# A change to a kernel

A Trainium2 kernel in raw Bass. Each change is traced through the code before it is run; then its result is given, and at the end why.

## The inputs

The reference program's inputs, by name, type and shape:

~~~text
L0_attn_x: float32 [8, 512, 128]
L0_attn_Wq: float32 [128, 128]
L0_attn_bq: float32 [128]
L0_attn_Wk: float32 [128, 128]
L0_attn_bk: float32 [128]
L0_attn_Wv: float32 [128, 128]
L0_attn_bv: float32 [128]
L0_attn_Wo: float32 [128, 128]
L0_attn_bo: float32 [128]
L0_ffn_Wg: float32 [128, 16]
L0_ffn_bg: float32 [16]
L0_ffn_W1: float32 [16, 128, 512]
L0_ffn_b1: float32 [16, 512]
L0_ffn_W2: float32 [16, 512, 128]
L0_ffn_b2: float32 [16, 128]
L1_attn_W_qkv: float32 [384, 128]
L1_ffn_Wq: float32 [128, 128]
L1_ffn_bq: float32 [128]
L1_ffn_Wk: float32 [128, 128]
L1_ffn_bk: float32 [128]
L1_ffn_Wv: float32 [128, 128]
L1_ffn_bv: float32 [128]
L1_ffn_Wo: float32 [128, 128]
L1_ffn_bo: float32 [128]
L1_ffn_router_w: float32 [128, 1]
L1_ffn_router_b: float32 [1]
L1_ffn_W1: float32 [4, 128, 512]
L1_ffn_b1: float32 [4, 512]
L1_ffn_W2: float32 [4, 512, 128]
L1_ffn_b2: float32 [4, 128]
L1_ffn_ln1_g: float32 [128]
L1_ffn_ln1_b: float32 [128]
L1_ffn_ln2_g: float32 [128]
L1_ffn_ln2_b: float32 [128]
~~~

## The kernel

This version passes the check below. Parts that the changes do not touch are left out, as marked.

~~~python
from contextlib import ExitStack
import concourse.bass as bass
from concourse import mybir
ALU = mybir.AluOpType
ACT = mybir.ActivationFunctionType
AX = mybir.AxisListType.X
F32 = mybir.dt.float32
F16 = mybir.dt.float16
I32 = mybir.dt.int32
ds = bass.ds
P = 128
B = 8
S = 512
D = 128
N = B * S
T = S // P
NT = N // P
H = 512
HC = H // P
E0 = 16
CAP = N // E0
E1 = 4
# ... lines 23 to 28 stand in the diff
REGION = N + PAIR
ROWS1 = 3 * REGION + U1 * PAIR
FILLS = 18
NH = 16
DH = D // NH
G = 4
EPS = 1e-5
SCALE_H = float(DH) ** -0.5
WP = H + HC * D + HC + D
WCOL = {}
at = 0
for name, width in (("ident", D), ("q0", D), ("k0", D), ("bq0", 1),
                    ("v0", D), ("o0", D), ("g0", E0), ("q1", D), ("k1", D), ("v1", D), ("qh", D), ("kh", D), ("vh", D),
                    ("oh", D), ("gauss", S), ("bk0", 1), ("bv0", 1), ("bvh", 1)):
    WCOL[name] = (at, at + width)
    at += width
WTOT = at
WFIRST = WCOL["bq0"][1]
RCOL = {}
at = 0
for name, width in (("bo0", D), ("bg0", T * E0), ("rev0", E0), ("boh", D), ("g1", D), ("b1", D),
                    ("g2", D), ("b2", D), ("rw", D), ("bqh", D), ("bkh", D), ("rb", 1), ("iota", P), ("iota256", U1), ("tile", NT), ("place", 1)):
# ... lines 51 to 53 left out
CCOL = {"ident": 0, "tri": D, "ones": 2 * D}
CTOT = 3 * D
VPAD = 16
def build(nc, x_in, w_in, r_in, c_in, pack0_in, pack1_in, out):
    slots0 = nc.dram_tensor("slots0", (N, D), F32).ap()
    y0 = nc.dram_tensor("expert_rows0", (N, D), F32).ap()
    slots1 = nc.dram_tensor("slots1", (ROWS1, RW), F32).ap()
    ctx = ExitStack()
    with ctx:
        def sb(name, shape, dt=F32):
            return ctx.enter_context(nc.sbuf_tensor(name, shape, dt))
# ... lines 65 to 67 left out
        bank = [psum[:, i * 512:(i + 1) * 512] for i in range(8)]
# ... lines 69 to 71 left out
        x_rows = sb("x_rows", [P, NT, RW])
# ... lines 73 to 79 left out
        def W(name):
            return w_all[:, WCOL[name][0]:WCOL[name][1]]
        def R(name):
            return r_all[:, RCOL[name][0]:RCOL[name][1]]
        def C(name):
            return c_all[:, CCOL[name]:CCOL[name] + D]
        def xt(i, of=x_all):
            return x_rows[:, i, of:of + D]
        def x4(i, of=x_all):
            return x_rows[:, i * T:(i + 1) * T, of:of + D]
        def bank3(i, a, b):
            return bank[i][:, 0:a * b].rearrange("p (a b) -> p a b", a=a)
        def bcast(ap, n):
            return ap.unsqueeze(2).broadcast_to([P, ap.shape[1], n])
# ... lines 94 to 101 left out
        xn = sb("xn", [P, T, D])
# ... lines 103 to 120 left out
        held = sb("held", [P, 2 * T, E1])
        oh = sb("oh", [P, NT, E0], F16)
        one = {n: sb("r_" + n, [P, NT]) for n in
               ("lmax", "lsum", "ginv", "gate", "best", "pos", "late", "at", "col", "key", "keyf", "gt",
                "ef")}
        oni = {n: sb("ri_" + n, [P, NT], I32) for n in ("key", "floor", "e")}
        shared = sb("shared", [P, 4 * 4 * S])
        ptm = shared[:, :].rearrange("p (r j n) -> p r j n", r=4, j=4)
        wx = shared[:, 0:NX * WP].rearrange("p (s w) -> p s w", s=NX)
        otm = sb("otm", [P, 2, S])
        toti = sb("toti", [P, E1], I32)
        pairs = sb("pairs", [P, E1])
        starts = sb("starts", [P, E1])
        which = sb("which", [P, 3, U1])
        esum = sb("esum", [P, U1])
        e_of = sb("e_of", [P, U1], I32)
        off_of = sb("off_of", [P, U1], I32)
# ... lines 138 to 144 stand in the diff
        yo = sb("yo", [P, NX, 2, D])
# ... lines 146 to 152 stand in the diff
        ve1 = sb("ve1", [P, 2, 2])
        rs1 = sb("rs1", [P, 2, 2])
        qrows = sb("qrows", [P, 2, G, T, D], F16)
        krows = sb("krows", [P, G, T, D], F16)
        ks = sb("ks", [P, 2, G, T, P], F16)
        qs1 = sb("qs1", [P, 2, G, T, P], F16)
        qs2 = sb("qs2", [P, 2, S], F16)
        vh = sb("vh", [P, 2, VPAD + T * NH * 32])
        rch = sb("rch", [P, T, NH])
        ath = sb("ath", [P, T, D])
        atT = sb("atT", [P, 2, PAIR])
        def by_group(ap, t):
            return ap.rearrange("p (g t c) -> p g t c", g=G, t=T)[:, :, t, :]
        class Signals(dict):
            def __init__(self, phase):
                self.phase = phase
            def __missing__(self, name):
# ... lines 170 to 174 left out
        ready = sem("constants_set")
# ... lines 176 to 188 left out
        GL = Signals("gate0")
        X0 = Signals("exp0")
        X1 = Signals("exp1")
        F = Signals("norm1")
# ... lines 193 to 199 left out
        def normalised(p, s, b, dst, mean, var_e, r):
            nc.gpsimd.tensor_tensor(dst, x4(b), mean.broadcast_to([P, T, D]), ALU.subtract)
            lines["gpsimd"](nc.gpsimd.tensor_tensor(r, var_e, neg_half[:, 0:T], ALU.pow))
            nc.gpsimd.tensor_tensor(dst, dst, bcast(r, D), ALU.mult).then_inc(s["xn"], 1)
        def attn_sp(sp, s, src, behind=lambda: None):
            def body(it, first, last):
                if not first:
                    sp.wait_ge(s["x_loaded"], 16 * it)
                sp.dma_start(x4(it), src[ds(it * S, S), :].rearrange("(t p) d -> p t d", p=P)
# ... lines 209 to 217 left out
        def one_head_pe(pe, s, layer, out_product):
            gated = out_product
            def gate_turn(b):
                pe.wait_ge(GL["xn"], b + 1)
                for t in range(T):
                    ins = nc.tensor.transpose(bank[3][:, t * P:(t + 1) * P], xt(b * T + t, s_all), W("ident"))
                ins.then_inc(GL["xT_ps"], 1)
            def gate_logits(b):
                pe.wait_ge(GL["xT"], b + 1)
                for t in range(T):
                    ins = nc.tensor.matmul(bank[3][:, t * E0:(t + 1) * E0], xgT[:, b % 2, t * P:(t + 1) * P], W("g0"),
                                           start=True, stop=True)
                ins.then_inc(GL["lg_ps"], 1)
            def gate_ranks(b):
# ... lines 232 to 236 left out
                for t in range(T - 1):
                    nc.tensor.matmul(ranks[:, t + 1:, :], C("ones"),
                                     oh[:, b * T + t, :].unsqueeze(1).broadcast_to([P, T - 1 - t, E0]),
                                     start=False, stop=False, skip_group_check=True)
                ins = nc.tensor.matmul(ranks, C("ones"), ohs[:, b, :].unsqueeze(1).broadcast_to([P, T, E0]),
                                       start=False, stop=True)
                ins.then_inc(GL["rank_ps"], 1)
            def transposes(it, first):
                pe.wait_ge(s["xn"], it + 1)
# ... lines 246 to 249 left out
                for t in range(T):
                    ins = nc.tensor.transpose(bank[0][:, t * P:(t + 1) * P], xn[:, t, :], W("ident"))
                ins.then_inc(s["xT_ps"], 1)
            def queries_keys(it, start):
# ... lines 254 to 256 left out
                nc.tensor.matmul(bank[1][:, :], W("q0") if gated else wqk[:, :], xnT[:, :], start=True, stop=True
# ... lines 258 to 262 left out
                nc.tensor.matmul(bank[2][:, :], W("k0"), xnT[:, :], start=True, stop=True).then_inc(s["k_ps"], 1)
            def head_turn():
                pe.wait_ge(M["xn"], 1)
                for t in range(T):
                    ins = nc.tensor.transpose(bank[3][:, t * P:(t + 1) * P], xh[:, t, :], W("ident"))
                ins.then_inc(s["hx_ps"], 1)
            def head_product(name):
                pe.wait_ge(s["hx"], 1)
                for t in range(T):
                    ins = nc.tensor.matmul(by_group(bank[3], t), hx[:, t * P:(t + 1) * P], W(name + "h"),
                                           start=True, stop=True)
                ins.then_inc(s["h" + name + "_ps"], 1)
            def values(it):
# ... lines 276 to 281 left out
                rows_of(xnT, wvo[:, :] if gated else W("v" + layer))
# ... lines 283 to 298 left out
            def turn(it, t, early):
# ... lines 300 to 304 left out
                for c in range(T):
                    ins = nc.tensor.transpose(bank[6 + t % 2][:, c * P:(c + 1) * P],
                                              pr[:, t % 2, c * P:(c + 1) * P], W("ident"))
# ... lines 308 to 353 left out
            if gated:
                pe.wait_ge(consts, 48)
                nc.tensor.matmul(bank[7][:, 0:D], W("bvh").broadcast_to([P, P]), W("oh"), start=True, stop=True)
                nc.tensor.matmul(bank[7][:, D:2 * D], W("q1"), W("k1"), start=True, stop=True).then_inc(C1["fold_ps"], 1)
                nc.tensor.matmul(bank[5][:, 0:D], W("v0"), W("o0"), start=True, stop=True)
                nc.tensor.matmul(bank[5][:, D:2 * D], W("bv0").broadcast_to([P, P]), W("o0"), start=True, stop=True
# ... lines 360 to 373 left out
        def one_head_act(act, s, bq, bv):
            gated = bv is not None
            def gate_turned(b):
                act.wait_ge(GL["xT_ps"], b + 1)
# ... lines 378 to 383 left out
            def x_copy(it, start=False):
                act.wait_ge(s["xT_ps"], it + 1)
# ... lines 386 to 388 left out
            def q_copy(it):
                act.wait_ge(s["q_ps"], it + 1)
                nc.scalar.activation(qT[:, :], bank[1][:, :], ACT.Identity, bias=bq,
                                     scale=1.0 if gated else float(D) ** -0.5).then_inc(s["q"], 1)
# ... lines 393 to 438 left out
        def one_head_dve(v, s, bk, mask):
            gated = mask is not None
            then = lines["vector"]
            def logits(b):
                part = slice(b * T, (b + 1) * T)
                v.wait_ge(GL["lg_ps"], b + 1)
                nc.vector.tensor_tensor(lg[:, b % 2, :, :], bank3(3, T, E0), R("bg0").rearrange("p (t e) -> p t e", t=T),
# ... lines 446 to 450 left out
            def choice(b):
                part = slice(b * T, (b + 1) * T)
                rev = R("rev0").unsqueeze(1).broadcast_to([P, T, E0])
# ... lines 454 to 459 left out
            def place(b):
                part = slice(b * T, (b + 1) * T)
                v.wait_ge(GL["rank_ps"], b + 1)
                nc.vector.tensor_tensor(wide[0][:, b % 2, :, :], ranks, oh[:, part, :], ALU.mult).then_inc(GL["pos"], 1)
                v.wait_ge(GL["pos"], b + 1)
                then(nc.vector.tensor_reduce(one["pos"][:, part], wide[0][:, b % 2, :, :], AX, ALU.add))
                nc.vector.tensor_scalar(one["late"][:, part], one["pos"][:, part], float(CAP), None, ALU.is_ge)
                then(nc.vector.scalar_tensor_tensor(out=one["at"][:, part], in0=one["best"][:, part], scalar=-float(CAP),
                                                    in1=one["pos"][:, part], op0=ALU.mult, op1=ALU.add))
                then(nc.vector.scalar_tensor_tensor(out=one["col"][:, part], in0=one["late"][:, part], scalar=float(PAD),
                                                    in1=one["at"][:, part], op0=ALU.mult, op1=ALU.add))
                nc.vector.tensor_scalar(slot_all[:, part], one["col"][:, part], float(N), None, ALU.add
                                        ).then_inc(GL["slot"], 1)
                then(nc.vector.tensor_reduce(ohsum[:, :], oh[:, part, :].rearrange("p t e -> p e t"), AX, ALU.add))
                nc.vector.tensor_tensor(ohs[:, b + 1, :], ohs[:, b, :], ohsum[:, :], ALU.add).then_inc(GL["ohs"], 1)
                v.wait_ge(GL["ex"], b + 1)
                then(nc.vector.tensor_reduce(one["lsum"][:, part], wide[2][:, b % 2, :, :], AX, ALU.add))
                then(nc.vector.reciprocal(one["ginv"][:, part], one["lsum"][:, part]))
                then(nc.vector.scalar_tensor_tensor(out=one["gate"][:, part], in0=one["late"][:, part], scalar=0.5,
                                                    in1=one["ginv"][:, part], op0=ALU.is_lt, op1=ALU.mult))
# ... lines 480 to 505 left out
            def statistics(it):
# ... lines 507 to 512 left out
                if it >= 2:
                    v.wait_ge(s["xn"], it - 1)
                ln_stats(v, s, it)
            def new_statistics(it):
# ... lines 517 to 523 left out
                if mask is None:
                    v.wait_ge(s["mv2"], it + 1)
                    nc.vector.tensor_copy(mv_all[:, ds(it * T, T), :], mv2[:, :, :]).then_inc(s["mv_all"], 1)
            def body(it, first, more):
# ... lines 528 to 534 left out
                if gated and it >= 3:
                    place(it - 3)
# ... lines 537 to 555 left out
            if not gated:
                v.wait_ge(s["rstd"], 1)
                v.wait_ge(s["stats"], 1)
                for t in range(T):
                    ins = nc.vector.tensor_scalar(xn[:, t, :], xt(t), mv[:, 0, t, 0:1], rstd[:, t:t + 1],
                                                  ALU.subtract, ALU.mult)
                ins.then_inc(s["xn"], 1)
            statistics(1)
            if gated:
# ... lines 565 to 567 left out
                nc.vector.tensor_tensor(R("boh"), bank[7][:, 0:D], R("boh"), ALU.add).then_inc(C1["fold"], 1)
                for k in range(RW - 2 * D):
                    nc.vector.tensor_scalar(x_rows[:, :, 2 * D + k], R("tile"), float(P), R("place"), ALU.mult, ALU.add
                                            ).then_inc(C1["ids"], 1)
                v.wait_ge(A["wvo_ps"], 1)
                nc.vector.tensor_tensor(R("bo0"), bank[5][:, D:2 * D], R("bo0"), ALU.add)
# ... lines 574 to 577 left out
            if gated:
                place(B - 3)
            final(B - 1, 2)
            final(B - 1, 3)
            if gated:
                v.wait_ge(GL["xn"], B - 1)
            new_statistics(B - 1)
            if gated:
# ... lines 586 to 591 left out
                ins.then_inc(GL["xn"], 1)
                logits(B - 2)
                choice(B - 2)
                place(B - 2)
                logits(B - 1)
                choice(B - 1)
                place(B - 1)
        def one_head_pool(p, s, bo, heads_ready=None):
            def norm(it, first):
                p.wait_ge(s["stats"], it + 1)
                if not first:
                    p.wait_ge(s["xT_ps"], it)
                lines["gpsimd"](nc.gpsimd.tensor_tensor(var_eps[:, :], mv[:, it % 2, :, 1], eps[:, 0:T], ALU.add))
                normalised(p, s, it, xn[:, :, :], mv[:, it % 2, :, 0:1], var_eps[:, :], rstd[:, :])
            def gate_rows(b):
                p.wait_ge(s["mv2"], b + 1)
                lines["gpsimd"](nc.gpsimd.tensor_tensor(var2[:, :], mv2[:, :, 1], eps[:, 0:T], ALU.add))
                normalised(p, GL, b, x4(b, s_all), mv2[:, :, 0:1], var2[:, :], rstd2[:, :])
            def dispatch(b):
                p.wait_ge(GL["slot"], b + 1)
                p.wait_ge(GL["fill"], 32)
                for i in range(b * T, (b + 1) * T):
                    nc.gpsimd.indirect_dma_start(
                        out=slots0, out_offset=bass.IndirectOffsetOnAxis(ap=slot_all[:, i:i + 1], axis=0),
                        in_=xt(i, s_all), in_offset=None, bounds_check=N - 1, oob_is_err=False
                    ).then_inc(GL["disp"], 16)
            def collect(b):
                for i in range(b * T, (b + 1) * T):
                    nc.gpsimd.indirect_dma_start(
                        out=xt(i, s_all), out_offset=None, in_=y0,
                        in_offset=bass.IndirectOffsetOnAxis(ap=slot_all[:, i:i + 1], axis=0),
                        bounds_check=N - 1, oob_is_err=False).then_inc(s[f"y{b % 4}"], 16)
# ... lines 624 to 639 left out
            else:
                for it in range(B):
# ... lines 642 to 646 left out
                    nc.gpsimd.tensor_tensor(x4(it), x4(it), bo.unsqueeze(1).broadcast_to([P, T, D]), ALU.add
# ... lines 648 to 658 left out
        def first_sp(sp, s):
            def weights(u):
                sp.dma_start(wx[:, u % NX, :], pack0_in[ds(u, 1), :, :].rearrange("o p w -> (o p) w")
                             ).then_inc(s[f"w{u % NX}"], 16)
            def rows(u):
                sp.dma_start(rg[:, u % NX, :, 0:D], slots0[ds(u * CAP, CAP), :].rearrange("(t p) d -> p t d", p=P)
                             ).then_inc(s[f"g{u % NX}"], 16)
            for u in range(NX):
                weights(u)
            for at in range(0, ROWS1 // P, 2 * NX):
                n = min(2 * NX, ROWS1 // P - at)
                sp.dma_start(slots1.rearrange("(p r) w -> p r w", p=P)[:, at:at + n, :],
                             rg[:, 0:n // 2, :, :].rearrange("p s t w -> p (s t) w")).then_inc(F["fill"], 16)
            sp.wait_ge(F["fill"], 16 * FILLS)
            sp.wait_ge(GL["disp"], 16 * NT)
            for u in range(NX):
                rows(u)
            for u in range(E0):
                sp.wait_ge(s["yo"], u + 1)
                if u + NX < E0:
                    rows(u + NX)
                    weights(u + NX)
                sp.dma_start(y0[ds(u * CAP, CAP), :].rearrange("(t p) d -> p t d", p=P), yo[:, u % NX, :, :]
                             ).then_inc(s[f"st{u % NX}"], 16)
        def first_pe(pe, s):
            def turn(u):
                pe.wait_ge(s[f"g{u % NX}"], 16 * (u // NX + 1))
                for t in range(2):
                    ins = nc.tensor.transpose(bank[4 * (u % 2)][:, t * P:(t + 1) * P], rg[:, u % NX, t, 0:D], W("ident"))
                ins.then_inc(s["xT_ps"], 1)
            def hidden(u):
                pe.wait_ge(s["xT"], u + 1)
                pe.wait_ge(s[f"w{u % NX}"], 16 * (u // NX + 1))
                for c in range(HC):
                    ins = nc.tensor.matmul(bank[4 * (u % 2) + 1 + c // 2][:, (c % 2) * PAIR:(c % 2 + 1) * PAIR],
# ... lines 694 to 696 left out
            def outer(u):
                if u >= 2:
                    pe.wait_ge(s["yo"], u - 1)
# ... lines 700 to 715 left out
        def first_act(act, s):
            def rows_copy(u):
                act.wait_ge(s["xT_ps"], u + 1)
                nc.scalar.copy(exT[:, u % 2, :], bank[4 * (u % 2)][:, 0:PAIR]).then_inc(s["xT"], 1)
            rows_copy(0)
            for u in range(E0):
# ... lines 722 to 724 left out
                for c in range(2):
                    at = H + HC * D + c
                    ins = nc.scalar.activation(hT[:, u % 2, c, :], bank[4 * (u % 2) + 1][:, c * PAIR:(c + 1) * PAIR],
# ... lines 728 to 731 left out
        def first_dve(v, s):
            def relu_half(u):
# ... lines 734 to 736 left out
                for c in range(2, HC):
                    at = H + HC * D + c
                    ins = nc.vector.tensor_scalar(hT[:, u % 2, c, :], bank[4 * (u % 2) + 2][:, (c - 2) * PAIR:(c - 1) * PAIR],
                                                  wx[:, u % NX, at:at + 1], 0.0, ALU.add, ALU.max)
                ins.then_inc(s["hb"], 1)
            def rows(u):
                v.wait_ge(s["y_ps"], u + 1)
                if u >= NX:
                    v.wait_ge(s[f"st{u % NX}"], 16 * (u // NX))
                nc.vector.tensor_tensor(yo[:, u % NX, :, :], bank3(4 * (u % 2) + 3, 2, D),
                                        wx[:, u % NX, WP - D:WP].unsqueeze(1).broadcast_to([P, 2, D]), ALU.add
                                        ).then_inc(s["yo"], 1)
            relu_half(0)
            for u in range(E0):
                if u + 1 < E0:
                    relu_half(u + 1)
                rows(u)
# ... lines 754 to 792 left out
        def round_tiles(r):
            return slice(ROUNDS[r][0] * T, ROUNDS[r][1] * T)
# ... lines 795 to 807 left out
        def heads_pe(pe):
# ... lines 809 to 817 left out
            def score(unit):
# ... lines 819 to 824 left out
                for a in range(2):
                    j = 2 * (p % 2) + a
                    rows = slice(32 * j, 32 * j + 32)
                    ins = nc.tensor.matmul(bank[first + a], qs1[rows, par, g, t, :], ks[rows, par, g, :, :],
                                           start=True, stop=True)
                ins.then_inc(s["s_full"], 1)
            def turned(unit):
# ... lines 832 to 836 left out
                rows = slice(32 * j, 32 * j + 32)
                nc.tensor.matmul(x, ks[rows, n // G % 2, n % G, c, :], qs2[rows, n % 2, :],
                                 start=True, stop=True).then_inc(s["t_full"], 1)
            def mix(m, half):
# ... lines 841 to 847 left out
                part = slice(half * PAIR, (half + 1) * PAIR)
# ... lines 849 to 855 left out
            def do(unit):
# ... lines 857 to 865 left out
                if kind == "xT":
                    pe.wait_ge(s["xn"], b + 1)
                    for t in range(T):
                        ins = nc.tensor.transpose(x[:, t * P:(t + 1) * P], xh[:, t, :], W("ident"))
                elif kind in ("Q", "K"):
                    pe.wait_ge(s["t_free"], T_NO["xT", b, 0] + 1)
                    for t in range(T):
                        ins = nc.tensor.matmul(by_group(x, t), xnT[:, t * P:(t + 1) * P],
                                               W("qh" if kind == "Q" else "kh"), start=True, stop=True)
                elif kind == "V":
                    turned_rows = xnT[:, :] if b else hx
                    for t in range(T):
                        ins = nc.tensor.matmul(x[:, t * D:(t + 1) * D], turned_rows[:, t * P:(t + 1) * P], W("vh"),
                                               start=True, stop=True)
                elif kind == "RK":
                    tiles = round_tiles(b)
                    n = tiles.stop - tiles.start
                    part = x[:, 0:n * E1].rearrange("p (t e) -> p t e", t=n)
                    pe.wait_ge(F["oh"], b + 1)
                    pe.wait_ge(F["ohs"], b + 1)
                    nc.tensor.matmul(part, C("tri"), oh[:, tiles, 0:E1], start=True, stop=False)
                    for t in range(n - 1):
                        nc.tensor.matmul(part[:, t + 1:, :], C("ones"),
                                         oh[:, tiles.start + t, 0:E1].unsqueeze(1).broadcast_to([P, n - 1 - t, E1]),
                                         start=False, stop=False, skip_group_check=True)
                    ins = nc.tensor.matmul(part, C("ones"), ohs[:, b, 0:E1].unsqueeze(1).broadcast_to([P, n, E1]),
# ... lines 892 to 898 left out
                elif kind == "BT":
                    pe.wait_ge(s["otm"], 2 * b + 2)
                    for a in range(2):
                        for half in range(2):
                            at, t = 2 * a + half, 2 * k + a
                            ins = nc.tensor.transpose(x[:, at * P:(at + 1) * P], otm[:, half, t * P:(t + 1) * P],
                                                      W("ident"))
                elif kind == "AT":
                    pe.wait_ge(s["s_free"], S_NO["BT", b, k] + 1)
                    for a in range(2):
                        ins = nc.tensor.transpose(x[:, a * P:(a + 1) * P], ath[:, 2 * k + a, :], W("ident"))
                elif kind == "WO":
                    pe.wait_ge(s["t_free"], T_NO["AT", b, k] + 1)
                    for a in range(2):
                        ins = nc.tensor.matmul(x[:, a * P:(a + 1) * P], atT[:, k, a * P:(a + 1) * P], W("oh"),
# ... lines 914 to 921 left out
        def heads_act(act):
            s = M
            def do(unit):
# ... lines 925 to 949 left out
                elif kind == "AT":
                    ins = nc.scalar.copy(atT[:, k, :], x[:, 0:PAIR])
# ... lines 952 to 957 left out
            def key_sums(b):
                act.wait_ge(F["dot"], b + 1)
# ... lines 960 to 962 left out
                ins.then_inc(F["key"], 1)
# ... lines 964 to 970 left out
        def heads_dve(v):
# ... lines 972 to 977 left out
            def do(unit):
# ... lines 979 to 986 left out
                elif kind == "BT":
# ... lines 988 to 990 left out
                    nc.vector.tensor_tensor(ath[:, 2 * k:2 * k + 2, :].rearrange("p t (h e) -> p t h e", h=NH),
                                            x4d[:, :, :, 0:DH], inv.unsqueeze(3).broadcast_to([P, 2, NH, DH]), ALU.mult
                                            ).then_inc(s["s_free"], 1)
                elif kind == "WO":
                    part = slice(2 * k, 2 * k + 2)
                    nc.vector.tensor_tensor(x4(b, s_all)[:, part, :], x[:, 0:PAIR].rearrange("p (t d) -> p t d", t=2),
                                            x4(b, s_all)[:, part, :], ALU.add).then_inc(s["s_free"], 1)
# ... lines 998 to 1000 left out
                    if k == 1:
                        lines["vector"](ins)
                        if b > 0:
                            v.wait_ge(F["xc"], b)
                        for t in range(T):
                            ins = nc.vector.bn_aggr(mv2[:, t, :], stats2[:, t, :])
                        ins.then_inc(F["mv"], 1)
                elif kind == "RK":
                    place(b, x)
            then = lines["vector"]
            def choose(r):
                part = round_tiles(r)
                n = part.stop - part.start
                key, keyf, gt, ef = (one[name][:, part] for name in ("key", "keyf", "gt", "ef"))
                then(nc.vector.tensor_scalar(oni["key"][:, part], key, R("rb"), None, ALU.add))
                then(nc.vector.tensor_copy(keyf, oni["key"][:, part]))
                then(nc.vector.scalar_tensor_tensor(out=gt, in0=key, scalar=R("rb"), in1=keyf, op0=ALU.add, op1=ALU.is_lt))
# ... lines 1018 to 1020 left out
                nc.vector.tensor_tensor(oh[:, part, 0:E1], R("iota")[:, 0:E1].unsqueeze(1).broadcast_to([P, n, E1]),
                                        bcast(ef, E1), ALU.is_equal).then_inc(F["oh"], 1)
            def place(r, x):
                part = round_tiles(r)
                n = part.stop - part.start
                ranks1 = x[:, 0:n * E1].rearrange("p (t e) -> p t e", t=n)
                v.wait_ge(F["oh"], r + 1)
                nc.vector.tensor_tensor(held[:, 0:n, :], ranks1, oh[:, part, 0:E1], ALU.mult).then_inc(s["s_free"], 1)
                v.wait_ge(s["s_free"], S_NO["RK", r, 0] + 1)
                then(nc.vector.tensor_reduce(one["pos"][:, part], held[:, 0:n, :], AX, ALU.add))
                nc.vector.scalar_tensor_tensor(out=slot_all[:, part], in0=one["ef"][:, part], scalar=float(REGION),
                                               in1=one["pos"][:, part], op0=ALU.mult, op1=ALU.add).then_inc(F["slot"], 1)
                then(nc.vector.tensor_reduce(ohsum[:, 0:E1], oh[:, part, 0:E1].rearrange("p t e -> p e t"), AX, ALU.add))
                nc.vector.tensor_tensor(ohs[:, r + 1, 0:E1], ohs[:, r, 0:E1], ohsum[:, 0:E1], ALU.add
                                        ).then_inc(F["ohs"], 1)
            def last_rows():
                b = B - 1
                v.wait_ge(F["mv"], B)
                for t in range(T):
                    ins = nc.vector.scalar_tensor_tensor(out=xt(b * T + t, s_all), in0=xt(b * T + t, s_all),
                                                         scalar=mv2[:, t, 0:1], in1=R("g1"),
                                                         op0=ALU.subtract, op1=ALU.mult)
                then(ins)
                v.wait_ge(F["rstd"], B)
                for t in range(T):
                    ins = nc.vector.scalar_tensor_tensor(out=xt(b * T + t, s_all), in0=xt(b * T + t, s_all),
                                                         scalar=rstd2[:, t:t + 1], in1=R("b1"),
                                                         op0=ALU.mult, op1=ALU.add)
                ins.then_inc(F["x1"], 1)
                v.wait_ge(F["x1"], B)
                v.wait_ge(F["key"], B - 1)
                then(nc.vector.tensor_tensor(dots, x4(b, s_all), R("rw").unsqueeze(1).broadcast_to([P, T, D]), ALU.mult))
                then(nc.vector.tensor_reduce(one["key"][:, b * T:], dots, AX, ALU.add))
            def units_of_rows(x):
                total = x[:, P:P + E1]
                then(nc.vector.tensor_scalar(toti[:, :], total, float(PAIR - 1), None, ALU.add))
                then(nc.vector.tensor_scalar(toti[:, :], toti[:, :], 8, None, ALU.logical_shift_right))
                then(nc.vector.tensor_copy(pairs[:, :], toti[:, :]))
                nc.vector.tensor_scalar(coef[:, :], pairs[:, :], -float(PAIR), float(REGION), ALU.mult, ALU.add)
# ... lines 1060 to 1062 left out
                for e in range(1, E1):
                    ins = nc.vector.tensor_scalar(which[:, e - 1, :], R("iota")[:, 0:U1], starts[:, e:e + 1], None, ALU.is_ge)
                then(ins)
                then(nc.vector.tensor_tensor(esum[:, :], which[:, 0, :], which[:, 1, :], ALU.add))
                nc.vector.tensor_tensor(e_of[:, :], esum[:, :], which[:, 2, :], ALU.add).then_inc(F["e_of"], 1)
                at = R("iota256")
# ... lines 1069 to 1075 left out
                ins.then_inc(F["off"], 1)
            nc.vector.memset(ohs[:, 0, :], 0.0).then_inc(F["ohs"], 1)
            for u in range(-LEAD, END):
                for unit in units(u):
                    do(unit)
                if u < STEPS and u % 32 == 29 and u // 32 in ROUND_OF:
                    v.wait_ge(F["key"], u // 32)
# ... lines 1083 to 1087 left out
        def heads_norm_pool(p):
# ... lines 1089 to 1093 left out
            def normalised(b):
# ... lines 1095 to 1100 left out
                lines["gpsimd"](nc.gpsimd.tensor_tensor(xh, x4(b), mv_all[:, ds(b * T, T), 0:1].broadcast_to([P, T, D]),
                                                        ALU.subtract))
                nc.gpsimd.tensor_tensor(xh, xh, bcast(rstd_all[:, ds(b * T, T)], D), ALU.mult
                                        ).then_inc(s["xn"], 1)
                p.wait_ge(s["xn"], b + 1)
                nc.gpsimd.tensor_tensor(x4(b, s_all), xh, R("boh").unsqueeze(1).broadcast_to([P, T, D]), ALU.add
                                        ).then_inc(s["sres"], 1)
            return deviations, normalised
        def heads_pool(p):
            s = M
            deviations, normalised = heads_norm_pool(p)
            def split(b):
                for name, src in (("q", qT[:, :] if b else hq), ("k", kT[:, :] if b else hk)):
# ... lines 1114 to 1121 left out
                    rows = (qrows[:, b % 2, :, :, :] if name == "q" else krows[:, :, :, :]).rearrange(
# ... lines 1123 to 1126 left out
                    bias = R(f"b{name}h").rearrange("p (g c) -> p g c", g=G).unsqueeze(2).broadcast_to([P, G, T, D // G])
                    lines["gpsimd"](nc.gpsimd.tensor_tensor(src4, src4, bias, ALU.add))
                    src8 = src.rearrange("p (a d) -> p a d", d=DH)
                    if name == "q":
                        nc.gpsimd.memset(rows[:, :, 3 * DH:3 * DH + 1], 0.0)
                    both = rows[:, :, 0:2 * step].rearrange("p a (h d) -> p a h d", h=2)[:, :, :, 0:DH]
                    lines["gpsimd"](nc.gpsimd.tensor_copy(both, src8.unsqueeze(2).broadcast_to([P, T * NH, 2, DH])))
                    nc.gpsimd.tensor_tensor(rows[:, :, at:at + DH], src8, rows[:, :, 0:DH], ALU.subtract
                                            ).then_inc(s[name + "_split"], 1)
            def deviation1(b):
                p.wait_ge(F["mv"], b + 1)
                lines["gpsimd"](nc.gpsimd.tensor_tensor(var2[:, :], mv2[:, :, 1], eps[:, 0:T], ALU.add))
                nc.gpsimd.tensor_tensor(rstd2[:, :], var2[:, :], neg_half[:, 0:T], ALU.pow).then_inc(F["rstd"], 1)
            def norm1(b):
                xw = x4(b, s_all)
                deviation1(b)
                nc.gpsimd.tensor_tensor(xw, xw, mv2[:, :, 0:1].broadcast_to([P, T, D]), ALU.subtract).then_inc(F["xc"], 1)
                p.wait_ge(F["rstd"], b + 1)
                p.wait_ge(F["xc"], b + 1)
                lines["gpsimd"](nc.gpsimd.tensor_tensor(xw, xw, bcast(rstd2[:, :], D), ALU.mult))
                lines["gpsimd"](nc.gpsimd.tensor_tensor(xw, xw, R("g1").unsqueeze(1).broadcast_to([P, T, D]), ALU.mult))
                nc.gpsimd.tensor_tensor(xw, xw, R("b1").unsqueeze(1).broadcast_to([P, T, D]), ALU.add
                                        ).then_inc(F["x1"], 1)
                p.wait_ge(F["x1"], b + 1)
                if b > 0:
# ... lines 1152 to 1159 stand in the diff
                    nc.gpsimd.indirect_dma_start(
                        out=slots1, out_offset=bass.IndirectOffsetOnAxis(ap=slot_all[:, i:i + 1], axis=0),
                        in_=x_rows[:, i, :], in_offset=None, bounds_check=ROWS1 - 1, oob_is_err=False
                    ).then_inc(F["disp"], 16)
            split(0)
            normalised(1)
            deviations(slice(2 * T, NT), B)
            for b in range(B):
                if b + 1 < B:
# ... lines 1169 to 1179 stand in the diff
        def heads_sp(sp):
            s = M
            def turn_pieces(b):
                sp.wait_ge(s["q_split"], b + 1)
                sp.dma_start_transpose(qs1[:, b % 2, :, :, :].rearrange("p g t n -> p (g t) n"),
                                       qrows[:, b % 2, :, :, :].rearrange("p g t c -> p (g t c)")).then_inc(s["q_in"], 16)
                sp.wait_ge(s["k_split"], b + 1)
                sp.dma_start_transpose(ks[:, b % 2, :, :, :].rearrange("p g t n -> p (g t) n"),
                                       krows[:, :, :, :].rearrange("p g t c -> p (g t c)")).then_inc(s["k_in"], 16)
            def turn_maxima(n):
                sp.wait_ge(s["s_free"], S_NO["S", n, 7] + 1)
                sp.dma_start_transpose(qs2[:, n % 2, :].rearrange("p (t n) -> p t n", t=T),
                                       qrows[:, n // G % 2, n % G, :, :].rearrange("p t c -> p (t c)")).then_inc(s["q2_in"], 16)
            sp.wait_ge(s["ones"], 1)
            turn_pieces(0)
            for n in range(B * G):
                turn_maxima(n)
                if n % G == 2 and n // G + 1 < B:
                    turn_pieces(n // G + 1)
        def second_sp(sp, s):
            def expert(u):
                return sp.value_load(e_of[0:1, u:u + 1], min_val=0, max_val=E1 - 1)
            def place(u):
                return sp.value_load(off_of[0:1, u:u + 1], min_val=0, max_val=ROWS1 - PAIR)
            def weights(u, e):
# ... lines 1205 to 1212 stand in the diff
            at = place(0)
            sp.wait_ge(F["disp"], 16 * NT)
            rows(0, at)
# ... lines 1216 to 1236 stand in the diff
                pe.wait_ge(s[f"w{u % NX}"], 16 * (u // NX + 1))
                for c in range(HC):
                    w = wx[:, u % NX, c * P:(c + 1) * P]
                    ins = nc.tensor.matmul(bank[4 * (u % 2) + 1 + c // 2][:, (c % 2) * PAIR:(c % 2 + 1) * PAIR],
                                           w, exT[:, u % 2, :], start=True, stop=True)
                    if c % 2:
                        ins.then_inc(s["hb_ps" if c > 1 else "ha_ps"], 1)
            def outer(u):
                if u >= 2:
                    pe.wait_ge(s["yr"], u - 1)
                for t in range(2):
                    for c in range(HC):
                        if t == 0 and c % 2 == 0:
                            pe.wait_ge(s["hb" if c else "ha"], u + 1)
                        w = wx[:, u % NX, H + c * D:H + (c + 1) * D]
                        ins = nc.tensor.matmul(bank[4 * (u % 2) + 3][:, t * D:(t + 1) * D],
                                               hT[:, u % 2, c, t * P:(t + 1) * P], w,
# ... lines 1254 to 1256 left out
            for u in range(U1 + 1):
                if u < U1:
                    hidden(u)
                if u + 1 < U1:
# ... lines 1261 to 1263 left out
        def second_act(act, s):
            def rows_copy(u):
                act.wait_ge(s["xT_ps"], u + 1)
                nc.scalar.copy(exT[:, u % 2, :], bank[4 * (u % 2)][:, 0:PAIR]).then_inc(s["xT"], 1)
            def relu(u):
# ... lines 1269 to 1271 left out
                for c in range(HC):
                    if c % 2 == 0:
                        act.wait_ge(s["hb_ps" if c else "ha_ps"], u + 1)
                    ins = nc.scalar.activation(hT[:, u % 2, c, :],
                                               bank[4 * (u % 2) + 1 + c // 2][:, (c % 2) * PAIR:(c % 2 + 1) * PAIR],
                                               ACT.Relu, bias=wx[:, u % NX, H + HC * D + c:H + HC * D + c + 1])
                    if c % 2:
                        ins.then_inc(s["hb" if c > 1 else "ha"], 1)
            def normal(u):
                act.wait_ge(s["nmr"], u + 1)
                if u >= 2:
                    act.wait_ge(s["yo"], u - 1)
                for t in range(2):
                    ins = nc.scalar.activation(yn[:, u % 2, t, :], yr[:, u % 2, t, :], ACT.Identity,
                                               bias=nmr[:, u % 2, t:t + 1], scale=rs1[:, u % 2, t:t + 1])
                ins.then_inc(s["yn"], 1)
            rows_copy(0)
            for u in range(U1 + 2):
                if u < U1:
                    relu(u)
                if u + 1 < U1:
                    rows_copy(u + 1)
                if u >= 2:
# ... lines 1295 to 1305 stand in the diff
                v.wait_ge(s["y_ps"], u + 1)
                if u >= 2:
                    v.wait_ge(s["yo"], u - 1)
                v.wait_ge(s["pre"], u + 1)
                nc.vector.tensor_tensor(yr[:, u % 2, :, :], bank3(4 * (u % 2) + 3, 2, D), pre[:, u % 2, :, :],
                                        ALU.add).then_inc(s["yr"], 1)
                v.wait_ge(s["yr"], u + 1)
                for t in range(2):
                    ins = nc.vector.bn_stats(st1[:, t, :], yr[:, u % 2, t, :])
                lines["vector"](ins)
                for t in range(2):
                    ins = nc.vector.bn_aggr(mv1[:, u % 2, t, :], st1[:, t, :])
                lines["vector"](ins)
                nc.vector.tensor_scalar(ve1[:, u % 2, :], mv1[:, u % 2, :, 1], EPS, None, ALU.add
                                        ).then_inc(s["var"], 1)
            def shift(u):
                v.wait_ge(s["rs"], u + 1)
                nc.vector.scalar_tensor_tensor(out=nmr[:, u % 2, :], in0=mv1[:, u % 2, :, 0], scalar=-1.0,
                                               in1=rs1[:, u % 2, :], op0=ALU.mult, op1=ALU.mult).then_inc(s["nmr"], 1)
            def final(u):
                v.wait_ge(s["yn"], u + 1)
                lines["vector"](nc.vector.tensor_tensor(yn[:, u % 2, :, :], yn[:, u % 2, :, :],
# ... lines 1328 to 1334 stand in the diff
                if u + 1 < U1:
# ... lines 1336 to 1350 stand in the diff
                    p.wait_ge(s["yn"], u - 1)
                nc.gpsimd.tensor_tensor(rs1[:, u % 2, :], ve1[:, u % 2, :], neg_half[:, 0:2], ALU.pow
                                        ).then_inc(s["rs"], 1)
            def deliver(u):
                p.wait_ge(s["ids"], u + 1)
                p.wait_ge(s["yo"], u + 1)
                for t in range(2):
                    nc.gpsimd.indirect_dma_start(
                        out=out, out_offset=bass.IndirectOffsetOnAxis(ap=ids[:, u % NI, t:t + 1], axis=0),
                        in_=yo[:, u % NX, t, :], in_offset=None,
                        bounds_check=N - 1, oob_is_err=False).then_inc(s[f"s{u % NX}"], 16)
            numbers(0)
            for u in range(U1 + 2):
                if u + 1 < U1:
                    numbers(u + 1)
                if u < U1:
                    deviation(u)
                if u >= 2:
                    deliver(u - 2)
        block = ctx.enter_context(nc.Block())
        @block.sync
        def _(sp):
            def constants():
                sp.dma_start(r_all[:, :], r_in).then_inc(consts, 16)
                sp.dma_start(c_all[:, :], c_in).then_inc(consts, 16)
            attn_sp(sp, A, x_in, constants)
# ... lines 1377 to 1383 stand in the diff
        @block.scalar
        def _(act):
            act.dma_start(w_all[:, 0:WFIRST], w_in[:, 0:WFIRST]).then_inc(first_weights, 16)
            act.dma_start(w_all[:, WFIRST:], w_in[:, WFIRST:]).then_inc(consts, 16)
            act.wait_ge(first_weights, 16)
            nc.scalar.copy(rinv[:, 0:1], W("bq0"))
            one_head_act(act, A, W("bq0"), W("bv0"))
            first_act(act, X0)
            one_head_act(act, C1, 0.0, None)
            heads_act(act)
            second_act(act, X1)
# ... lines 1395 to 1402 stand in the diff
            heads_dve(v)
            second_dve(v, X1)
        @block.gpsimd
        def _(p):
            lines["gpsimd"] = Line(p, sem("gpsimd_done"))
            nc.gpsimd.memset(neg_half[:, :], -0.5).then_inc(ready, 1)
            nc.gpsimd.memset(eps[:, :], EPS).then_inc(ready, 1)
            vh_heads = vh[:, :, VPAD:].rearrange("p b (h e) -> p b h e", e=32)
            nc.gpsimd.memset(vh[:, :, 0:VPAD], 0.0).then_inc(ready, 1)
            nc.gpsimd.memset(vh_heads[:, :, :, DH + 1:], 0.0).then_inc(ready, 1)
            nc.gpsimd.memset(vh_heads[:, :, :, DH:DH + 1], 1.0).then_inc(ready, 1)
            p.wait_ge(ready, READY)
            one_head_pool(p, A, R("bo0"))
            nc.gpsimd.memset(qrows[:, :, :, :, :], 0.0)
            lines["gpsimd"](nc.gpsimd.memset(krows[:, :, :, :], 0.0))
            nc.gpsimd.memset(krows[:, :, :, 3 * DH::32], 1.0).then_inc(M["ones"], 1)
            deviations, normalised = heads_norm_pool(p)
# ... lines 1420 to 1433 left out
def lay_out(x):
# ... lines 1435 to 1452 left out
    put("ident", np.eye(P, dtype=f))
    place = np.arange(S, dtype=f)
    put("gauss", np.exp(f(-0.5) * ((place - f(S / 2)) / f(S / 4)) ** 2) * f(float(D) ** -0.5))
# ... lines 1456 to 1469 left out
    row("b2", x["L1_ffn_ln2_b"])
# ... lines 1471 to 1475 left out
    row("iota256", PAIR * np.arange(U1, dtype=f))
    row("tile", np.arange(NT, dtype=f))
    row("place", np.arange(P, dtype=f)[:, None])
# ... lines 1479 to 1482 left out
    def pack(e, w1, b1, w2, b2):
# ... lines 1484 to 1487 left out
        out[:, :, WP - D:] = b2[:, None, :]
        return out
    return {
        "x": np.ascontiguousarray(x["L0_attn_x"]).reshape(N, D),
        "weights": w, "rows": r, "constants": c,
# ... lines 1493 to 1495 left out
def program(nc, arrays):
    args = [nc.dram_tensor(name, a.shape, mybir.dt.from_np(a.dtype), kind="ExternalInput").ap()
            for name, a in arrays.items()]
    out = nc.dram_tensor("out", (N, D), F32, kind="ExternalOutput").ap()
# ... lines 1500 to 1509 left out
~~~

## The check

Each version is built for the chip and then run in the instruction-level simulator with its race detector on. The run must end, and the outputs must be finite and agree with the reference within bounds. A version can fail by a data race, a semaphore race, a deadlock, NaN or inf, wrong values, a read of memory that it has not written, or a refusal by the build. The simulator fills memory that was never written with NaN and refuses most reads of bytes that still belong to an earlier tile. The race detector takes semaphore waits and drains, with what follows from them, as order. Queue order serves between TensorE's matmuls and transposes, except in the row-tile case below; on another engine it does not order a compute instruction's write after an earlier compute instruction's read, whatever the distance. It also counts as data races, when nothing orders them, two engines on one PSUM bank and 32-partition quadrant, reads included; two matmuls from different row tiles of one tiling mode into one bank and quadrant; and two Pool instructions in which different Q7 cores both read or both write the same 16 partitions, the cores being counted from each operand's start partition. A wait on an engine's compute instruction covers its earlier compute instructions. Most reads of SBUF or PSUM bytes last written under another tensor's name are refused, padding included.

## Change 1, to the kernel above

~~~diff
--- before.py
+++ after.py
@@ -23,6 +23,7 @@
 PAIR = 2 * P
 U1 = 19
 NX = 4
+NR = 6
 NI = 2 * NX
 PAD = 8192
 RW = 2 * D + 4
@@ -138,7 +139,7 @@
         at_of = sb("at_of", [P, 2, U1])
         coef = sb("coef", [P, E1])
         ids = sb("ids", [P, NI, 2], I32)
-        rg = sb("rg", [P, NX, 2, RW])
+        rg = sb("rg", [P, NR, 2, RW])
         exT = sb("exT", [P, 2, PAIR])
         hT = pr_mem[:, :].rearrange("p (s c n) -> p s c n", s=2, c=HC)
         yb = sb("yb", [P, 2, 2, D])
@@ -146,7 +147,6 @@
         yr = sb("yr", [P, 2, 2, D])
         yn = sb("yn", [P, 2, 2, D])
         pre = sb("pre", [P, 2, 2, D])
-        bx = sb("bx", [P, 4, 2, D])
         nmr = sb("nmr", [P, 2, 2])
         st1 = sb("st1", [P, 2, 6])
         mv1 = sb("mv1", [P, 2, 2, 2])
@@ -1152,8 +1152,13 @@
                     p.wait_ge(F["key"], b)
                 nc.gpsimd.tensor_tensor(dots, xw, R("rw").unsqueeze(1).broadcast_to([P, T, D]), ALU.mult
                                         ).then_inc(F["dot"], 1)
+            def residual(b):
+                p.wait_ge(s["xn"], b + 1)
+                nc.gpsimd.tensor_tensor(x4(b), x4(b), R("b2").unsqueeze(1).broadcast_to([P, T, D]), ALU.add
+                                        ).then_inc(F["res"], 1)
             def dispatch(r):
                 p.wait_ge(F["slot"], r + 1)
+                p.wait_ge(F["res"], round_tiles(r).stop // T)
                 if r == 0:
                     p.wait_ge(F["fill"], 16 * FILLS)
                 for i in range(NT)[round_tiles(r)]:
@@ -1169,11 +1174,13 @@
                     split(b + 1)
                 if b > 0:
                     norm1(b - 1)
+                    residual(b - 1)
                 if b + 2 < B:
                     normalised(b + 2)
                 if b in (3, 5, 7):
                     dispatch((b - 3) // 2)
             dispatch(len(ROUNDS) - 2)
+            residual(B - 1)
             deviation1(B - 1)
             p.wait_ge(F["x1"], B)
             dispatch(len(ROUNDS) - 1)
@@ -1205,8 +1212,8 @@
                 sp.dma_start(wx[:, u % NX, :], pack1_in[ds(e, 1), :, :].rearrange("o p w -> (o p) w")
                              ).then_inc(s[f"w{u % NX}"], 16)
             def rows(u, at):
-                sp.dma_start(rg[:, u % NX, :, :], slots1[ds(at, PAIR), :].rearrange("(t p) w -> p t w", p=P)
-                             ).then_inc(s[f"g{u % NX}"], 16)
+                sp.dma_start(rg[:, u % NR, :, :], slots1[ds(at, PAIR), :].rearrange("(t p) w -> p t w", p=P)
+                             ).then_inc(s[f"g{u % NR}"], 16)
             sp.wait_ge(F["e_of"], 1)
             weights(0, expert(0))
             sp.wait_ge(F["off"], 1)
@@ -1216,21 +1223,26 @@
             for u in range(1, NX):
                 weights(u, expert(u))
                 rows(u, place(u))
+            for u in range(NX, NR):
+                rows(u, place(u))
             for u in range(NX, U1):
-                e, at = expert(u), place(u)
+                e = expert(u)
                 sp.wait_ge(s["pre"], u - NX + 1)
-                sp.wait_ge(s["ids"], u - NX + 1)
-                sp.wait_ge(s["xT_ps"], u - NX + 1)
-                rows(u, at)
                 sp.wait_ge(s["y_ps"], u - NX + 1)
                 weights(u, e)
+                r = u + NR - NX
+                if r < U1:
+                    at = place(r)
+                    sp.wait_ge(s["yo"], r - NR + 1)
+                    sp.wait_ge(s["ids"], r - NR + 1)
+                    rows(r, at)
             for slot in range(NX):
                 sp.wait_ge(s[f"s{slot}"], 32 * ((U1 - slot + NX - 1) // NX))
         def second_pe(pe, s):
             def turn(u):
-                pe.wait_ge(s[f"g{u % NX}"], 16 * (u // NX + 1))
+                pe.wait_ge(s[f"g{u % NR}"], 16 * (u // NR + 1))
                 for t in range(2):
-                    ins = nc.tensor.transpose(bank[4 * (u % 2)][:, t * P:(t + 1) * P], rg[:, u % NX, t, 0:D], W("ident"))
+                    ins = nc.tensor.transpose(bank[4 * (u % 2)][:, t * P:(t + 1) * P], rg[:, u % NR, t, 0:D], W("ident"))
                 ins.then_inc(s["xT_ps"], 1)
             def hidden(u):
                 pe.wait_ge(s["xT"], u + 1)
@@ -1295,11 +1307,9 @@
                     normal(u - 2)
         def second_dve(v, s):
             def ahead(u):
-                v.wait_ge(s[f"g{u % NX}"], 16 * (u // NX + 1))
+                v.wait_ge(s[f"g{u % NR}"], 16 * (u // NR + 1))
                 v.wait_ge(s[f"w{u % NX}"], 16 * (u // NX + 1))
-                nc.vector.tensor_tensor(bx[:, u % 4, :, :], rg[:, u % NX, :, D:2 * D],
-                                        R("b2").unsqueeze(1).broadcast_to([P, 2, D]), ALU.add)
-                nc.vector.tensor_tensor(pre[:, u % 2, :, :], rg[:, u % NX, :, 0:D],
+                nc.vector.tensor_tensor(pre[:, u % 2, :, :], rg[:, u % NR, :, 0:D],
                                         wx[:, u % NX, WP - D:WP].unsqueeze(1).broadcast_to([P, 2, D]), ALU.add
                                         ).then_inc(s["pre"], 1)
             def statistics(u):
@@ -1328,7 +1338,7 @@
                                                         R("g2").unsqueeze(1).broadcast_to([P, 2, D]), ALU.mult))
                 if u >= NX:
                     v.wait_ge(s[f"s{u % NX}"], 32 * (u // NX))
-                nc.vector.tensor_tensor(yo[:, u % NX, :, :], yn[:, u % 2, :, :], bx[:, u % 4, :, :], ALU.add
+                nc.vector.tensor_tensor(yo[:, u % NX, :, :], yn[:, u % 2, :, :], rg[:, u % NR, :, D:2 * D], ALU.add
                                         ).then_inc(s["yo"], 1)
             ahead(0)
             for u in range(U1 + 2):
@@ -1336,15 +1346,16 @@
                     ahead(u + 1)
                 if u >= 2:
                     final(u - 2)
+                if 1 <= u <= U1:
+                    shift(u - 1)
                 if u < U1:
                     statistics(u)
-                    shift(u)
         def second_pool(p, s):
             def numbers(u):
-                p.wait_ge(s[f"g{u % NX}"], 16 * (u // NX + 1))
+                p.wait_ge(s[f"g{u % NR}"], 16 * (u // NR + 1))
                 if u >= NI:
                     p.wait_ge(s[f"s{u % NX}"], 32 * ((u - NI) // NX + 1))
-                nc.gpsimd.tensor_copy(ids[:, u % NI, :], rg[:, u % NX, :, 2 * D]).then_inc(s["ids"], 1)
+                nc.gpsimd.tensor_copy(ids[:, u % NI, :], rg[:, u % NR, :, 2 * D]).then_inc(s["ids"], 1)
             def deviation(u):
                 p.wait_ge(s["var"], u + 1)
                 if u >= 2:
@@ -1377,7 +1388,7 @@
             sp.wait_ge(ready, READY)
             for half in range(2):
                 sp.dma_start(slots0[ds(half * (N // 2), N // 2), :].rearrange("(p r) d -> p (r d)", p=P),
-                             rg[:, :, :, :].rearrange("p s t w -> p (s t w)")[:, 0:N * D // (2 * P)]).then_inc(GL["fill"], 16)
+                             rg[:, 0:NX, :, :].rearrange("p s t w -> p (s t w)")[:, 0:N * D // (2 * P)]).then_inc(GL["fill"], 16)
             first_sp(sp, X0)
             heads_sp(sp)
             second_sp(sp, X1)
@@ -1395,8 +1406,8 @@
         @block.vector
         def _(v):
             lines["vector"] = Line(v, sem("vector_done"))
-            nc.vector.memset(rg[:, :, :, 0:2 * D], 0.0).then_inc(ready, 1)
-            nc.vector.memset(rg[:, :, :, 2 * D:], float(PAD)).then_inc(ready, 1)
+            nc.vector.memset(rg[:, 0:NX, :, 0:2 * D], 0.0).then_inc(ready, 1)
+            nc.vector.memset(rg[:, 0:NX, :, 2 * D:], float(PAD)).then_inc(ready, 1)
             one_head_dve(v, A, W("bk0"), W("gauss"))
             first_dve(v, X0)
             one_head_dve(v, C1, None, None)
~~~

### Trace

1. The diff, in order.
 - `NR = 6` is new. `rg` grows from NX to NR slots and `bx` goes.
 - `residual(b)` on Pool adds `b2` into `x4(b)` and raises `F["res"]`. `dispatch(r)` waits on it. It is called after `norm1(b-1)` and once for B-1.
 - `rows` in second_sp uses `u % NR`, with semaphores g0..g5. Rows 4 and 5 are preloaded. The steady loop loads weights(u), then rows(u+2) after waits on `yo` and `ids`. The `xT_ps` wait goes.
 - PE `turn`, DVE `ahead` and Pool `numbers` use NR. `ahead` loses the `bx` write, and `final` reads `rg[..., D:2 * D]`.
 - `shift(u-1)` moves before `statistics(u)`.
 - The slots0 fill and the two memsets are cut to `rg[:, 0:NX]`.

2. Space. A slot of `rg` is 2*260*4 = 2080 B, so two add 4160 B. `bx` was 4*2*128*4 = 4096 B. The net is +64 B per partition. The total cannot be formed from the printed lines.

3. Fills. `rg[:, 0:NX]` has 4*2*260 = 2080 elements and the slots0 fill takes 4096*128/256 = 2048. For slots1, ROWS1 = 3*4352+4864 = 17920, or 140 rows per partition; steps of 8 give 18 fills with n//2 at most 4. All sources stay in slots 0..3, which the memsets write. There are still two memsets, so READY holds.

4. Are slots 4 and 5 read unwritten? Their first access is rows(4) and rows(5), which write all 260 columns, and every reader waits for g4 or g5 at 16. Expert phase 0 uses `u % NX` only.

5. Residual against other uses of x4(b). `normalised(b)` reads `x4(b)` on Pool before its `then_inc(s["xn"], 1)`, and `residual` waits for xn >= b+1 with s = M, so the write after read is ordered by a wait. The one-head phase's reads and writes of x_all precede mv_all, which the normalisation consumes; the exact wait stands in left-out lines. WO, norm1 and last_rows touch only the `s_all` columns, which are separate. No printed line reads x_all after that except the dispatch. `R("b2")` came with the same r_all DMA as `R("g1")` and `R("b1")`, which Pool already reads in norm1.

6. Can `F["res"]` block dispatch? At b=3 residuals 0..2 are issued, so res reaches 3; at b=5 it reaches 5; at b=7 it reaches 7. ROUNDS is left out, but `F["slot"]` for a round needs keys from `dots`, issued by earlier norm1 calls on the same Pool queue: up to block 2 at b=3, 4 at b=5 and 6 at b=7. A later stop would already block on slot. dispatch(len-2) precedes `deviation1(B - 1)`, without which `last_rows` cannot make block 7's key, so its stop is at most 7. residual(7) comes next: xn reaches 8 through normalised(7) at b=5. The last dispatch asks for 8 and gets 8. The values match the old ones: x + b2 in fp32, moved through slots1.

7. Slot reuse in `rg`. rows(r) overwrites slot r%6, last read for u = r-6 by PE turn, DVE ahead, Pool numbers and DVE final. `sp.wait_ge(s["yo"], r - NR + 1)` covers final(r-6) and the earlier ahead(r-6). `sp.wait_ge(s["ids"], r - NR + 1)` covers numbers. Is PE covered without xT_ps? yo(u) follows yn(u), nmr(u), rs(u), var(u), yr(u), y_ps(u), and y_ps(u) comes from matmuls after turn(u). It is covered.
 First: rows(6) waits yo >= 1. Middle: rows(12) waits yo >= 7. Last: u=16 gives r=18, waiting yo >= 13; u=17 and 18 skip.

8. Semaphore counts. g0 receives u=0,6,12,18 and readers wait for 16,32,48,64. The next DMA on a slot starts only after yo and ids, hence after all three engines' waits. There is never more than one DMA in flight per g, so the hazard of two DMAs sharing one semaphore, which the Trainium skill describes under DMA bandwidth and descriptors, is absent.

9. Does final read arrived bytes? `ahead(u)` waited on g{u%NR} earlier on the same engine. At iteration u, final(u-2) runs after ahead(u+1), three slots apart, and step 7 keeps the slot.

10. wx reuse. weights(u) still waits pre and y_ps at u-3. ACT's bias reads are covered since y_ps needs hT. The removed waits concerned rg.

11. Deadlock over SP. weights(v) now sits behind rows(v+1), which waits yo >= v-4. DVE needs weights(v) at iteration v-1, where finals through final(v-4) have been issued in iteration v-2, so yo = v-3 is possible. For v=5: yo >= 1 is needed, and final(0) and final(1) precede ahead(5). For v=10: 6 needed, 7 available. rows(v) was issued at SP iteration v-2. PE hidden(v) waits on the same weights, and ACT normal(v-5) does not depend on hidden(v). No circle.

12. Moved shift. DVE iteration u: ahead(u+1), final(u-2), shift(u-1), statistics(u). Does final(u-2) need shift(u-1)? It needs normal(u-2), which needs shift(u-2), issued at iteration u-1. ACT relu(u) stands before normal(u-2) and needs PE work; outer's printed wait on DVE is yr >= u-1 for outer(u), satisfied by earlier statistics. Pool deviation(u-1) waits var >= u and yn >= u-2; before it on the queue, deliver(u-4) waits yo >= u-3, given by final(u-4) at iteration u-2. At u=1, shift(0) waits rs >= 1, given by deviation(0). At u=19: final(17), shift(18). At u=20, final(18) has nmr 19. Every step progresses.

13. Hazards of that move. statistics(u) rewrites mv1[u%2], read by shift(u-2): final(u-2) waited yn >= u-1, and normal(u-2) waited nmr, so it is ordered. ve1[u%2] was read by deviation(u-2), and shift(u-2) waited rs >= u-1. nmr[(u-1)%2] was read by normal(u-3), covered by final(u-3)'s yn wait. rs1[u%2] is rewritten after yn >= u-1. st1 is guarded by the Line waits.

14. pre[(u+1)%2]: its reader in statistics(u-1) is closed by `v.wait_ge(s["yr"], u + 1)` with that u. Dropping the `bx` write leaves no wait without a purpose.

15. Registers. `expert(u)` and `place(r)` are still two loads per turn, after `F["off"]`; r stays at or below 18 < U1.

16. Weighing. No fault was found. The riskiest new access is final's late read of rg against rows(u+6), closed by `sp.wait_ge(s["yo"], r - NR + 1)`. Next comes the in-place residual, closed by the xn wait and `F["res"]`. The remaining doubt is 64 bytes of space, three more semaphores and the left-out readers of x_all. The version is expected to pass.

Verdict before the run: it passes the check (chance of passing: 88 in 100).

### Result

The version passed the check. It also gave the right result on a Trainium2 chip.

## Why change 1 passed

A near version failed with a data race:

~~~text
RaceCondition: Single-core race (core 0)
WRITE(shared) without proper synchronization with prior op READ(shared) which is DVE instruction #1130, but this WRITE is only synchronized with DVE instructions through #1129. The current op is SDMA packets on HWDGE queue of SP (qSPDynamicHW) engines 0,1,2,3,4,5,6,7,8,9,10,11,12,13,14,15 (#136 on engine 0).
Prior Instruction I-5119 : DVE TensorTensor wait:S[exp1_w0]>=16 out=[dt.float32@pre_set:[[512, 128], [1, 256]]] in=[dt.float32@rg_set:[[3120, 128], [260, 2], [1, 128]], dt.float32@shared_set+1028:[[8192, 128], [0, 2], [1, 128]]] op=AluOpType.add  update:S[exp1_pre]++1
[cut]
~~~

From that version to this one:

~~~diff
--- before.py
+++ after.py
@@ -1228,4 +1228,5 @@
             for u in range(NX, U1):
                 e = expert(u)
+                sp.wait_ge(s["pre"], u - NX + 1)
                 sp.wait_ge(s["y_ps"], u - NX + 1)
                 weights(u, e)
~~~

The easiest place to break is the reuse of a `wx` slot by `weights(u)` in `second_sp`. Among that slot's readers is `ahead(u - NX)` on DVE, which adds `wx[:, u % NX, WP - D:WP]` and raises `pre`. The kept line `sp.wait_ge(s["pre"], u - NX + 1)` closes it. `y_ps` covers the matmuls and, through `hT`, the ACT bias reads, but `y_ps` 1 does not depend on `ahead(0)`.

The near version lacks only that line. Its message names a DVE TensorTensor with `wait:S[exp1_w0]>=16` and `update:S[exp1_pre]++1`, reading `shared_set+1028`. WP - D is 1156 - 128 = 1028, slot 0, so the reader is `ahead(0)`. The message gives the write as WRITE(shared) by an SP DMA without its offset. By the code, the first SP write to slot 0 after `weights(0)` is `weights(4)`, and the added line stands before it.

By the code, u = 4 is the only turn that needs the line. From u = 5 to 17, the previous turn's wait `yo` >= u - 4 already covers `final(u - 5)`, which DVE issues after `ahead(u - 2)` and so after `ahead(u - NX)`. Turn 17 has no `yo` wait, but for u = 18 the wait `yo` >= 13 of turn 16 covers `final(12)`, which DVE issues after `ahead(15)` and so after `ahead(14)`. The checker's rule that a wait on an engine's compute instruction covers its earlier compute instructions carries this.

For `rg`, the `yo` and `ids` waits order `rows(r)` after `final`, `ahead` and `numbers`, and the chain behind `yo` includes PE's `turn`. This version ran right on the chip; the near version on a chip was not run.

The trace in hindsight. The forecast was right. Step 10 holds the deciding line: "weights(u) still waits pre and y_ps at u-3", though it does not say that `y_ps` alone misses `ahead(0)`; step 16 ranked the `rg` read as riskier. Step 15 is false in "still two loads per turn": at u = 17 and 18, r is 19 and 20, so `place(r)` is skipped and one load remains. Steps 5 and 6 rested partly on left-out lines (earlier readers of `x_all`, ROUNDS), and step 13 on the unprinted Line class. The build and both runs settle the 64 bytes of space and the semaphore count; the passing check leaves no race from an unseen reader of `x_all`.

To carry over. When a prefetch loop's waits are moved or dropped, list every engine that reads each reused buffer and check the first reuse on its own, because later turns may be covered by another buffer's wait that the first turn has not yet met.
